# A change to a kernel

A Trainium2 kernel in raw Bass. Each change is traced through the code before it is run; then its result is given, and at the end why.

## The inputs

From the reference program:

~~~python
kernel_name = 'mk_xattn_ffn_d2_seqx_r4_0d88ba'
~~~

The reference program's inputs, by name, type and shape:

~~~text
x: float32 [16, 256, 256]
ctx_1024: float32 [16, 120, 256]
L0_ffn_w_gate: float32 [1024, 256]
L0_ffn_w_up: float32 [1024, 256]
L0_ffn_w_down: float32 [256, 1024]
L1_xattn_Wq1: float32 [256, 512]
L1_xattn_Wk1: float32 [256, 512]
L1_xattn_Wv1: float32 [256, 512]
L1_xattn_Wk2: float32 [256, 512]
L1_xattn_Wv2: float32 [256, 512]
L1_xattn_Wo: float32 [512, 256]
L1_xattn_bo: float32 [256]
L1_ffn_phi_w: float32 [2048, 256]
L1_ffn_phi_b: float32 [2048]
L1_ffn_expert_w: float32 [64, 256, 256]
L1_ffn_expert_b: float32 [64, 256]
~~~

## The kernel

This version passes the check below. Parts that the changes do not touch are left out, as marked.

~~~python
from contextlib import ExitStack
import concourse.bass as bass
from concourse import mybir
ALU = mybir.AluOpType
ACT = mybir.ActivationFunctionType
F32 = mybir.dt.float32
F16 = mybir.dt.float16
BF16 = mybir.dt.bfloat16
AX = mybir.AxisListType
P = 128
B, S, D = 16, 256, 256
T = B * S // P
DC = D // P
I = 120
INNER = 1024
HEADS, DH = 8, 64
HD = HEADS * DH
KEYS = S + I
NE, PS = 64, 32
# ... lines 20 to 25 stand in the diff
LANES = 8
STEPS = I + BLK - 1
UNROLL = 6
class Steps:
    def __init__(self, eng, sem):
        self.eng, self.sem, self.n = eng, sem, 0
    def did(self, ins):
        ins.then_inc(self.sem, 1)
        self.n = self.n + 1
    def seen(self):
        self.eng.wait_ge(self.sem, self.n)
    def then(self, ins):
        self.did(ins)
        self.seen()
    def rounds(self, start, i, each):
        self.n = start + i * each
# ... lines 42 to 52 left out
    own.then(dve.scalar_tensor_tensor(out=var, in0=var, scalar=1.0 / D, in1=tmp, op0=ALU.mult, op1=ALU.add))
# ... lines 54 to 59 left out
def staged(eng, n, *stages, unroll=2):
    deepest = max(lag for lag, _ in stages)
    head = -(-(deepest + unroll) // unroll) * unroll
    def static(j):
        for lag, body in stages:
            b = j - lag
            if 0 <= b < n:
                body(b, b % unroll, b // unroll, b >= unroll)
    for j in range(head):
        static(j)
    with eng.Fori(head // unroll, n // unroll) as i:
        for at in range(unroll):
            for lag, body in stages:
                body(unroll * i + (at - lag), (at - lag) % unroll, i + (at - lag) // unroll, True)
    for j in range(n, n + deepest):
        static(j)
def late(b, least):
    return not isinstance(b, int) or b >= least
def block_width(k):
    return min(BW, S - k * BW)
def program(nc, x, ctx, ctxT, w_gateT, w_upT, w_downT, wq1, wk1, wv1, wk2, wv2, wo, bo, phiT, phi_b,
            expert_w, expert_b, ident_c, lane_start_c, path_end_c, head_sel_c, consts, out, stop):
    cost_d = nc.dram_tensor("cost_d", [B, I, S], F32, kind="Internal").ap()
    path_d = nc.dram_tensor("path_d", [B, I, S], F32, kind="Internal").ap()
    with ExitStack() as top:
        resid = top.enter_context(nc.sbuf_tensor("resid", [P, T, D], F32))
        ident = top.enter_context(nc.sbuf_tensor("ident", [P, P], F32))
        psum = top.enter_context(nc.psum_tensor("psum", [P, 8, 512], F32))
        ps = [psum[:, i, :] for i in range(8)]
        mv = top.enter_context(nc.sbuf_tensor("mv", [P, T, 2], F32))
# ... lines 90 to 100 stand in the diff
        done = top.enter_context(nc.semaphore("out_written"))
        with nc.Block() as block:
            @block.sync
            def _(sp):
                sp.dma_start(out.rearrange("b (h p) d -> p (b h) d", p=P), resid[:]).then_inc(done, 16)
                sp.wait_ge(done, 16)
# ... lines 107 to 113 left out
def rstd_of(own, dve, roots, nth, var, root, rstd, tmp):
    var_ready, root_ready = roots
# ... lines 116 to 118 left out
    own.then(dve.reciprocal(rstd, root))
    own.then(dve.tensor_tensor(tmp, rstd, rstd, ALU.mult))
# ... lines 121 to 127 stand in the diff
        def sem(name):
            return c.enter_context(nc.semaphore(name))
        ones = sb("ones", [P, I])
# ... lines 131 to 133 left out
        xn = sb("xn", [P, 2, 2, D])
        xnT = sb("xnT", [P, 2, DC, S])
# ... lines 136 to 141 stand in the diff
        d2 = sb("d2", [P, 2, S])
        root = sb("root", [P, 2, S])
        dist = sb("dist", [P, 2, S])
        cost = sb("cost", [P, STEPS, BW])
        acc = sb("acc", [P, STEPS + 1, BW + 1])
        row = sb("row", [P, 2, BW + 1])
        least = sb("least", [P, BW])
        pick = sb("pick", [P, STEPS, 2, BW], BF16)
        left = sb("left", [P, STEPS, BW + 1], BF16)
        tie = sb("tie", [P, STEPS, BW], BF16)
        marks = sb("marks", [P, 2, BW + 1])
# ... lines 153 to 160 stand in the diff
        ones_set, cost_set = sem("ones_set"), sem("cost_set")
        xn_ready, xnT_psum, xnT_ready = sem("xn_ready"), sem("xnT_psum"), sem("xnT_ready")
        dots_psum, aa_ready, d2_ready, root_ready, dist_ready = (
            sem("dots_psum"), sem("aa_ready"), sem("d2_ready"), sem("root_ready"), sem("dist_ready"))
        cost_out, cost_in = [sem(f"cost_out{n}") for n in range(2)], sem("cost_in")
        row_ready, row_saved, mark_ready, mark_saved = (
# ... lines 167 to 172 stand in the diff
        def skewed_costs(eng, half):
            eng.wait_ge(cost_set, 1)
            for par in range(2):
                eng.wait_ge(cost_out[par], 16 * B // 2)
            for k in range(half, BLK, 2):
                w = block_width(k)
                eng.dma_start(cost[BLK - 1 - k:P:LANES, k:k + I, 0:w],
                              cost_d[:, :, k * BW:k * BW + w]).then_inc(cost_in, 16)
        def store_paths(eng, half):
            eng.wait_ge(mark_saved, STEPS)
            for k in range(half, BLK, 2):
                w = block_width(k)
                eng.dma_start(path_d[:, :, k * BW:k * BW + w],
                              path[BLK - 1 - k:P:LANES, k:k + I, 0:w]).then_inc(path_out, 16)
        with nc.Block() as block:
            @block.sync
            def _(sp):
                for q in range(4):
                    sp.dma_start(resid[:, 8 * q:8 * q + 8, :],
                                 x.rearrange("b (h p) d -> p (b h) d", p=P)[:, 8 * q:8 * q + 8, :]).then_inc(x_in, 16)
                sp.dma_start(ident[:], ident_c).then_inc(consts_in, 16)
                sp.dma_start(row[:, 0, 0:1], lane_start_c).then_inc(start_in, 16)
                sp.dma_start(inflow[:], path_end_c).then_inc(start_in, 16)
                sp.dma_start(ctx_all[:], ctx.rearrange("b i d -> i b d")).then_inc(ctx_in, 16)
                def load(b, par, r, again):
                    if again:
                        sp.wait_ge(dots_psum, b - 1)
# ... lines 200 to 205 stand in the diff
                    sp.dma_start(masks[:, QB * n:QB * (n + 1), :],
                                 path_d[QB * n:QB * (n + 1)].rearrange("b i s -> i b s")).then_inc(mask_in[n], 16)
            @block.gpsimd
            def _(pool):
                pool.memset(cost[:], BIG).then_inc(cost_set, 1)
                def store(b, par, r, again):
# ... lines 212 to 217 stand in the diff
                pe.wait_ge(ones_set, 1)
                def turn(b, par, r, again):
# ... lines 220 to 225 left out
                def products(b, par, r, again):
                    pe.wait_ge(ctxT_in[par], (r + 1) * 16)
                    pe.wait_ge(xnT_ready, (b + 1) * 2)
                    if again:
                        pe.wait_ge(d2_ready, b - 1)
# ... lines 231 to 248 left out
            def _(act):
                rstd_root(act, roots, 1, mv[:, :, 1], rroot[:])
                def transposed(b, par, r, again):
                    act.wait_ge(xnT_psum, b + 1)
                    act.activation(xnT[:, par].rearrange("p c s -> p (c s)"), xt_ps[par], ACT.Copy).then_inc(xnT_ready, 1)
                    act.activation(xsq[:, par].rearrange("p c s -> p (c s)"), xt_ps[par], ACT.Square).then_inc(xnT_ready, 1)
                def square_root(b, par, r, again):
                    if again:
                        act.wait_ge(dist_ready, b - 1)
                    act.wait_ge(d2_ready, b + 1)
                    act.activation(root[0:I, par, :], d2[0:I, par, :], ACT.Sqrt).then_inc(root_ready, 1)
                staged(act, B, (0, transposed), (1, square_root))
                skewed_costs(act, 1)
                act.wait_ge(row_ready, 1)
                act.activation(acc[:, 0, :], row[:, 0, :], ACT.Copy).then_inc(row_saved, 1)
                with act.Fori(0, STEPS // UNROLL) as i:
                    for n in range(UNROLL):
                        act.wait_ge(row_ready, UNROLL * i + n + 2)
                        act.activation(acc[:, UNROLL * i + n + 1, :], row[:, 1 - n % 2, :], ACT.Copy).then_inc(row_saved, 1)
                with act.Fori(0, STEPS // UNROLL) as i:
                    for n in range(UNROLL):
                        act.wait_ge(mark_ready, UNROLL * i + n + 1)
                        act.activation(path[:, STEPS - 1 - n - UNROLL * i, :], marks[:, n % 2, 1:], ACT.Copy).then_inc(mark_saved, 1)
                store_paths(act, 1)
            @block.vector
            def _(dve):
                own = Steps(dve, dve_steps)
                dve.memset(ones[:], 1.0).then_inc(ones_set, 1)
                dve.wait_ge(x_in, 64)
# ... lines 278 to 283 left out
                def normalise(b, par, r, again):
                    if again:
                        dve.wait_ge(xnT_psum, b - 1)
                    for h in range(2):
                        t = 2 * b + h
                        dve.tensor_scalar(xn[:, par, h, :], resid[:, t, :], mv[:, t, 0:1], rstd[:, bass.ds(t, 1)],
                                          ALU.subtract, ALU.mult).then_inc(xn_ready, 1)
                sums, newton = Steps(dve, sum_steps), Steps(dve, newton_steps)
                dve.wait_ge(ctx_in, 16)
                for b in range(B):
                    if b:
                        dve.wait_ge(aa_ready, b)
                    dve.tensor_tensor_reduce(csq[:], ctx_all[:, b, :], ctx_all[:, b, :], 1.0, 0.0,
                                             ALU.mult, ALU.add, aa[:, b:b + 1]).then_inc(aa_ready, 1)
                dve.wait_ge(aa_ready, B)
                def squares(b, par, rnd, again):
                    sums.rounds(0, b, 2)
                    dve.wait_ge(dots_psum, b + 1)
                    s = scr[0:I, 0, :]
                    sums.then(dve.tensor_scalar(s, dot_ps[par][0:I, S:2 * S], aa[:, bass.ds(b, 1)], None, ALU.add))
                    sums.then(dve.scalar_tensor_tensor(out=s, in0=dot_ps[par][0:I, 0:S], scalar=-2.0, in1=s,
                                                       op0=ALU.mult, op1=ALU.add))
                    dve.tensor_scalar(d2[0:I, par, :], s, 0.0, None, ALU.max).then_inc(d2_ready, 1)
                def distances(b, par, rnd, again):
                    newton.rounds(0, b, 5)
                    d, r, s, y = (d2[0:I, par, :], root[0:I, par, :], scr[0:I, 1, :], scr[0:I, 2, :])
                    dve.wait_ge(d2_ready, b + 1)
# ... lines 311 to 313 left out
                    newton.did(dve.tensor_tensor(s, r, r, ALU.mult))
                    newton.then(dve.tensor_scalar(y, r, 1e-18, 2.0, ALU.max, ALU.mult))
                    newton.did(dve.tensor_tensor(s, d, s, ALU.subtract))
                    newton.then(dve.reciprocal(y, y))
                    newton.then(dve.tensor_tensor(s, s, y, ALU.mult))
# ... lines 319 to 325 stand in the diff
                dve.wait_ge(start_in, 32)
                own.seen()
# ... lines 328 to 348 left out
                dve.wait_ge(row_saved, STEPS + 1)
# ... lines 350 to 380 left out
                def add(b, par, r, again):
                    dve.wait_ge(gathered, b + 1)
                    both = resid[:, bass.ds(2 * b, 2), :].rearrange("p h d -> p (h d)")
                    dve.tensor_tensor(both, both, xt_ps[par], ALU.add).then_inc(resid_ready, 1)
                    hold(dve, resid_ready, b + 1)
# ... lines 386 to 399 stand in the diff
        identb = sb("f_identb", [P, P], BF16)
        wabs = sb("wabs", [P, 3])
# ... lines 402 to 412 left out
        h = sb("f_h", [P, 2, INNER])
        hr = sb("f_hr", [P, 2, INNER])
        hq = sb("f_hq", [P, 2, INNER], BF16)
        hqT = sb("f_hqT", [P, 2, INNER], BF16)
        magic = sb("f_magic", [P, 1])
# ... lines 418 to 424 stand in the diff
        hr_ready, hq_ready, hq_psum, hqT_ready = sem("hr_ready"), sem("hq_ready"), sem("hq_psum"), sem("hqT_ready")
        down_psum, resid_new, magic_set = sem("down_psum"), sem("resid_new"), sem("magic_set")
        a_steps, b_steps = sem("f_a_steps"), sem("f_b_steps")
        gate_ps = psum[:, 0:2, :].rearrange("p a n -> p (a n)")
        up_ps = psum[:, 2:4, :].rearrange("p a n -> p (a n)")
        xq_ps = psum[:, 4, :].bitcast(BF16)
# ... lines 431 to 441 stand in the diff
                    if again:
                        pool.wait_ge(hq_psum, b - 1)
                    pool.wait_ge(hr_ready, b + 1)
                    pool.tensor_tensor(hq[:, par, :], hr[:, par, :], magic[:].to_broadcast([P, INNER]),
                                       ALU.subtract).then_inc(hq_ready, 1)
                pool.memset(magic[:], ROUND).then_inc(magic_set, 1)
                pool.wait_ge(magic_set, 1)
                pairs(pool, T, settle)
            @block.tensor
            def _(pe):
                pe.wait_ge(w_ones, 1)
                pe.wait_ge(setup, 4)
                pe.matmul(psum[:, 7, 0:3], ones[:], wabs[:], start=True, stop=True).then_inc(w_sums, 1)
# ... lines 455 to 486 left out
            def _(act):
                rstd_root(act, roots, 2, mv[:, :, 1], rroot[:])
                def first(b, par, r, again):
                    act.wait_ge(xq_psum, b + 1)
                    act.activation(xqT[:, par, :], xq_ps[:, 0:D], ACT.Copy).then_inc(xqT_ready, 1)
                    act.wait_ge(wide_psum, b + 1)
                    act.activation(silu[:, par, :], gate_ps, ACT.Silu, scale=ad[:, par, 0:1]).then_inc(silu_ready, 1)
                def second(b, par, r, again):
                    act.wait_ge(hq_psum, b + 1)
                    act.activation(hqT[:, par, :], hq_ps, ACT.Copy).then_inc(hqT_ready, 1)
                staged(act, T, (0, first), (1, second))
            @block.vector
            def _(dve):
# ... lines 500 to 507 stand in the diff
                dve.wait_ge(w_sums, 1)
                one.then(dve.tensor_scalar(wmean[:], psum[:, 7, 0:3], 1.0 / (D * INNER), 1e-5, ALU.mult, ALU.max))
                one.then(dve.reciprocal(wscale[:], wmean[:]))
                for n in range(3):
                    one.then(dve.tensor_scalar(w_t[n][:], w_f[n][:], wscale[:, n:n + 1], ROUND, ALU.mult, ALU.add))
# ... lines 513 to 515 left out
                def quantise(b, par, r, again):
# ... lines 517 to 528 left out
                    dve.tensor_scalar(xq[:, par, :], xr[:, par, :], ROUND, 127.0, ALU.subtract, ALU.min).then_inc(xq_ready, 1)
# ... lines 530 to 542 left out
                def add(b, par, r, again):
                    dve.wait_ge(down_psum, b + 1)
                    dve.scalar_tensor_tensor(out=resid[:, b, :], in0=down_ps[par], scalar=hd[:, par, :], in1=resid[:, b, :],
                                             op0=ALU.mult, op1=ALU.add).then_inc(resid_new, 1)
# ... lines 547 to 557 stand in the diff
        def sb(name, shape, dt=F32):
# ... lines 559 to 566 stand in the diff
        sel = sb("sel", [2 * HEADS, HEADS * P], BF16)
        identb = sb("identb", [P, P], BF16)
        rstd, rtmp, rroot = sb("rstd", [P, T]), sb("rtmp", [P, T]), sb("rroot", [P, T])
        xn = sb("xn", [P, 2, 2, D])
        xTh, xTl = sb("xTh", [P, DC, S], F16), sb("xTl", [P, DC, S], F16)
# ... lines 572 to 578 left out
        shiftT = sb("shiftT", [2 * HEADS, 2, S], BF16)
        probs = sb("probs", [P, 2, 2 * KT, S])
# ... lines 581 to 587 stand in the diff
        xn_ready, xt_psum, xTh_ready, xTl_ready = sem("xn_ready"), sem("xt_psum"), sem("xTh_ready"), sem("xTl_ready")
        q_psum, k_psum, v_psum, qh_ready, kh_ready = sem("q_psum"), sem("k_psum"), sem("v_psum"), sem("qh_ready"), sem("kh_ready")
# ... lines 590 to 597 left out
        simA_ps = psum[:, 3:5, 0:KEYS]
        pv_ps = psum[:, 5, 0:4 * VW].rearrange("p (g n) -> p g n", n=VW)
        bank = [psum[:, 6, :], psum[:, 7, :]]
        shift_ps = psum[:, 3, :].bitcast(BF16)[0:2 * HEADS, 0:S]
# ... lines 602 to 609 stand in the diff
                sp.dma_start(sel_f[:], head_sel_c).then_inc(w_in, 16)
                def load(b, par, r, again):
                    if again:
                        sp.wait_ge(cTl_ready, b - 1)
                    sp.dma_start(ctxTb[:, par], ctxT[b].rearrange("(c p) i -> p c i", p=P)).then_inc(ctx_in[par], 16)
# ... lines 615 to 640 stand in the diff
                        pe.wait_ge(bank_free[0], 5 * b)
                    if late(b, 3):
# ... lines 643 to 648 left out
                def product(dst, lhs, rhs, last=True):
                    for k in range(DC):
                        for n, (a, c) in enumerate(((0, 0), (0, 1), (1, 0))):
                            ins = pe.matmul(dst, lhs(a, k), rhs(c, k), start=(k == 0 and n == 0), stop=(k == DC - 1 and n == 2))
# ... lines 653 to 660 stand in the diff
                        pe.wait_ge(bank_free[1], 5 * b)
                    for n in range(2):
# ... lines 663 to 683 left out
                def turn_output(b, par, r, again):
                    pe.wait_ge(o_ready, PAIRS * (b + 1))
                    for g in range(2):
                        pe.wait_ge(bank_free[g], 5 * (min(b + 3, B) if isinstance(b, int) else b + 3))
# ... lines 688 to 715 left out
                def score(b, par, h, j):
                    lane, m = slice(64 * (h % 2), 64 * (h % 2) + 64), h // 2
                    slot = SLOT[h % 2][j]
                    dst = unit_ps[slot // 2][0:rows[j], (slot % 2) * S:(slot % 2 + 1) * S]
# ... lines 720 to 722 left out
                    pe.matmul(dst, kh[lane, par, m, keys], ql[lane, par, m, :], start=False, stop=False)
                    return pe.matmul(dst, kl[lane, par, m, keys], qh[lane, par, m, :], start=False, stop=True)
                def unit_free(b, p, n):
                    if late(UNITS * b + 3 * p + n, 3):
                        pe.wait_ge(exp_ready, UNITS * b + 3 * p + n - 2)
# ... lines 728 to 733 stand in the diff
                        unit_free(b, p, 0)
                        score(b, par, 2 * p, 0)
# ... lines 736 to 772 left out
                    heads += [(1, values(p - 1))] * (p > 0) + [(2, turn_output)] * (p == 1)
                staged(pe, B, (0, turn), (1, shifts), (2, values(PAIRS - 1)), (0, project), *heads)
# ... lines 775 to 780 stand in the diff
                    act.wait_ge(ctx_in[par], 16 * (r + 1))
                    act.activation(cTh[:, par], ctxTb[:, par], ACT.Copy).then_inc(cTh_ready, 1)
                    act.wait_ge(xt_psum, b + 1)
                    act.activation(xTh[:].rearrange("p c s -> p (c s)"), bank[0], ACT.Copy).then_inc(xTh_ready, 1)
                def projected(b, par, r, again):
                    for n in range(2):
                        act.wait_ge(q_psum, 2 * b + n + 1)
                        act.activation(qh[:, par, 2 * n:2 * n + 2, :].rearrange("p m s -> p (m s)"), bank[1 - n],
                                       ACT.Copy, scale=1.0 / WS).then_inc(qh_ready, 1)
                    for m in range(HEADS // 2):
                        act.wait_ge(k_psum, 4 * b + m + 1)
                        act.activation(kh[:, par, m, :], bank[1 - m % 2][:, 0:KEYS], ACT.Copy, scale=1.0 / WS).then_inc(kh_ready, 1)
                    if late(b, 2):
                        act.wait_ge(pv_psum, PAIRS * (b - 1))
                    for j in range(KT):
                        act.wait_ge(v_psum, KT * b + j + 1)
                        act.activation(v[0:rows[j], par, j, :, 0:DH],
                                       bank[1 - j % 2][0:rows[j], :].rearrange("p (h d) -> p h d", d=DH),
                                       ACT.Copy, scale=1.0 / WS).then_inc(bank_free[1 - j % 2], 1)
                def turned_output(b, par, r, again):
                    for n in range(2):
                        act.wait_ge(oT_psum, 2 * b + n + 1)
                        act.activation(oT[:, 2 * n:2 * n + 2, :].rearrange("p m s -> p (m s)"), bank[n], ACT.Copy).then_inc(oT_ready, 1)
# ... lines 804 to 813 left out
                def shifted(b, par, r, again):
                    act.wait_ge(shift_psum, b + 1)
                    act.activation(shiftT[:, par, :], shift_ps, ACT.Copy).then_inc(shiftT_ready, 1)
                exps = [(1, exponentials(p)) for p in range(PAIRS)]
                staged(act, B, (0, turned), (1, shifted), (0, projected), *exps[:2], (2, turned_output), *exps[2:])
            @block.vector
            def _(dve):
                own = Steps(dve, own_steps)
                dve.memset(v[:, :, :, :, DH:VW], 1.0).then_inc(setup, 1)
# ... lines 823 to 830 stand in the diff
                    for h in range(2):
                        dve.tensor_scalar(xn[:, par, h, :], resid[:, 2 * b + h, :], mv[:, 2 * b + h, 0:1],
                                          rstd[:, bass.ds(2 * b + h, 1)], ALU.subtract, ALU.mult).then_inc(xn_ready, 1)
                def less(out, psum_of, high):
                    return dve.scalar_tensor_tensor(out=out, in0=psum_of, scalar=1.0 / WS, in1=high, op0=ALU.mult, op1=ALU.subtract)
                def low_x(b, par, r, again):
                    dve.wait_ge(xTh_ready, b + 1)
                    flat = [x[:].rearrange("p c s -> p (c s)") for x in (xTh, xTl)]
                    dve.tensor_tensor(flat[1], bank[0], flat[0], ALU.subtract).then_inc(xTl_ready, 1)
# ... lines 840 to 854 left out
                def split(b, par, r, again):
# ... lines 856 to 860 left out
                    dve.scalar_tensor_tensor(out=shift[:, par, :, HEADS:], in0=top[:, par], scalar=-1.0,
                                             in1=shift[:, par, :, 0:HEADS], op0=ALU.mult, op1=ALU.subtract).then_inc(shift_ready, 1)
                def normal(p):
                    def body(b, par, r, again):
# ... lines 865 to 869 left out
                        for u in range(2):
                            ins = dve.tensor_tensor(o[:, par, :, (2 * p + u) * DH:(2 * p + u + 1) * DH],
# ... lines 872 to 888 left out
def moe(nc, psum, resid, mv, stats, ident, roots, phiT, phi_b, expert_w, expert_b, consts, out):
    PHI = 64.0
    Q = 4
    QS = SLOTS // Q
    QE = NE // Q
    ST = SLOTS // P
# ... lines 895 to 897 left out
    GW = GT * P
    with ExitStack() as outer:
        def sb(name, shape, dt=F32):
            return outer.enter_context(nc.sbuf_tensor("m_" + name, shape, dt))
        def sem(name):
            return outer.enter_context(nc.semaphore("m_" + name))
# ... lines 904 to 922 left out
        LT = 3
# ... lines 924 to 928 left out
        with nc.Block() as block:
            @block.sync
            def _(sp):
                sp.dma_start(selC_f[:], consts["selC"]).then_inc(c_in, 16)
                sp.dma_start(sel_sum[:], consts["sel_sum"]).then_inc(c_in, 16)
                rows = out.rearrange("b (h p) d -> p (b h) d", p=P)
                def store(b, par, r, again):
                    sp.wait_ge(y_added, 2 * b + 2)
                    sp.dma_start(rows[:, bass.ds(GT * b, GT), :], resid[:, bass.ds(GT * b, GT), :]).then_inc(stored, 16)
                pairs(sp, G, store)
                sp.wait_ge(stored, 16 * G)
            @block.tensor
            def _(pe):
                pe.wait_ge(c_in, 32)
                pe.wait_ge(selC_ready, 1)
                def logits(s):
                    def body(b, par, r, again):
                        if late(ST * b + s, LT):
                            pe.wait_ge(ex_ready, ST * b + s - LT + (2 if par == 0 and s < 2 else 1))
                        dst, slots, toks = lt_ps[(ST * par + s) % LT], slice(s * P, (s + 1) * P), bass.ds(GW * b, GW)
# ... lines 949 to 952 left out
                        pe.matmul(dst, selC[:], shiftC[:, toks], start=False, stop=True).then_inc(lt_psum, 1)
# ... lines 954 to 978 left out
            def _(act):
                def exponential(s):
                    def body(b, par, r, again):
                        act.wait_ge(lt_psum, ST * b + s + 1)
                        if late(b, 2):
                            act.wait_ge(cl_ready, ST * (b - 2) + s + 1)
                        act.activation(e[:, par, s, :], lt_ps[(ST * par + s) % LT], ACT.Exp, bias=phib_col[:, s:s + 1],
                                       scale=1.0 / PHI).then_inc(ex_ready, 1)
                    return body
                def high(s):
                    def body(b, par, r, again):
                        act.wait_ge(norm_ready, ST * b + s + 1)
                        if late(ST * b + s, 4):
                            act.wait_ge(y_step, ST * b + s - 3)
                        act.activation(ch[:, s % 4, :], e[:, par, s, :], ACT.Copy).then_inc(ch_ready, 1)
                    return body
                steps = []
                for s in range(ST):
                    steps += [behind(3, s, high), (0, exponential(s))]
                staged(act, G, *steps)
            @block.gpsimd
            def _(pool):
                def low(s):
                    def body(b, par, r, again):
                        pool.wait_ge(ch_ready, ST * b + s + 1)
                        pool.tensor_tensor(cl[:, s % 4, :], e[:, par, s, :], ch[:, s % 4, :], ALU.subtract).then_inc(cl_ready, 1)
                    return body
                staged(pool, G, *[(0, low(s)) for s in range(ST)])
            @block.vector
            def _(dve):
                dve.wait_ge(c_in, 32)
                dve.tensor_copy(selC[:], selC_f[:]).then_inc(selC_ready, 1)
                def accumulate(s):
                    def body(b, par, r, again):
# ... lines 1013 to 1020 left out
                        ins = dve.tensor_tensor(total[:, s % 2, :], before, e[:, par, s, :], ALU.add)
                        ins.then_inc(tot_ready, 2 if s == 1 else 1)
                    return body
                def normalise(s):
# ... lines 1025 to 1041 left out
def gather_slots(nc, psum, resid, mv, stats, ident, roots, phiT, phi_b, expert_w, expert_b, consts,
                 xTh, xTl, ph, pl, shiftC, phib_col, yh, yl, PHI, Q, QS, QE, ST, EP):
    with ExitStack() as c:
        def sb(name, shape, dt=F32):
            return c.enter_context(nc.sbuf_tensor("g_" + name, shape, dt))
        def sem(name):
            return c.enter_context(nc.semaphore("g_" + name))
        slots_in = sb("slots_in", [P, DC, SLOTS])
        cmax = sb("cmax", [P, T, Q, PS])
        with ExitStack() as c1:
            def sb1(name, shape, dt=F32):
                return c1.enter_context(nc.sbuf_tensor("g_" + name, shape, dt))
# ... lines 1054 to 1071 left out
            w_in, parts_in, setup = sem("w_in"), sem("parts_in"), sem("setup")
# ... lines 1073 to 1085 left out
            with nc.Block() as block:
                @block.sync
                def _(sp):
                    sp.dma_start(phi_f[:], phiT.rearrange("(c p) n -> p c n", p=P)).then_inc(w_in, 16)
                    sp.dma_start(pb_row, phi_b).then_inc(w_in, 16)
                    sp.dma_start(selD_f[:], consts["selD"]).then_inc(w_in, 16)
                    sp.dma_start(phib_col[:], consts["phi_b_col"]).then_inc(w_in, 16)
                    sp.wait_ge(parts_ready, 3)
                    for n in range(3):
                        sp.dma_start(pb3[n:n + 1, :], pb_parts[n]).then_inc(parts_in, 16)
                @block.tensor
                def _(pe):
# ... lines 1098 to 1106 left out
                    pe.wait_ge(setup, 3)
                    pe.wait_ge(phi_ready, 2)
                    pe.wait_ge(parts_in, 48)
                    with pe.Fori(0, Q) as q:
                        def logits(t, slot, r, again):
# ... lines 1112 to 1114 left out
                            dst, toks, cols = log_ps[slot], bass.ds(t * P, P), bass.ds(q * QS, QS)
# ... lines 1116 to 1119 left out
                            pe.matmul(dst, ones3[:], pb3[:, cols], start=False, stop=True).then_inc(log_psum, 1)
# ... lines 1121 to 1126 left out
                        def gather(t, slot, r, again):
# ... lines 1128 to 1132 left out
                            for k in range(DC):
                                high = xh[:, t, k * P:(k + 1) * P]
# ... lines 1135 to 1145 left out
                def _(act):
                    rstd_root(act, roots, 4, mv[:, :, 1], rroot[:])
                    def highs(b, par, r, again):
                        hold(act, xn_ready, b + 1)
                        act.activation(xh[:, b, :], xn[:, par, :], ACT.Copy).then_inc(xh_ready, 1)
                        hold(act, x_psum, b + 1)
                        act.activation(xTh[:, :, bass.ds(b * P, P)], x_ps[par].rearrange("p (c t) -> p c t", c=DC),
                                       ACT.Copy).then_inc(xTh_ready, 1)
                    pairs(act, T, highs)
                    with act.Fori(0, Q) as q:
                        def take_tops(t, slot, r, again):
                            act.wait_ge(spT_psum, T * q + t + 1)
                            act.activation(spT[:, slot % 2, :], spT_ps[0:2 * QE, 0:P], ACT.Copy).then_inc(spT_ready, 1)
# ... lines 1159 to 1164 left out
                        def high(t, slot, r, again):
# ... lines 1166 to 1169 left out
                            act.activation(dh[:, slot, :], e[:, slot, :], ACT.Copy).then_inc(dh_ready, 1)
                        staged(act, T, (0, take_tops), (0, exponential), (1, high), unroll=4)
                @block.gpsimd
                def _(pool):
                    with pool.Fori(0, Q) as q:
                        def product(t, slot, r, again):
                            u = T * q + t
                            pool.wait_ge(einv_ready, u + 1)
                            pool.tensor_tensor(e[:, slot, :].rearrange("p (n s) -> p n s", s=PS),
                                               e[:, slot, :].rearrange("p (n s) -> p n s", s=PS),
                                               einv[:, slot % 2, :].unsqueeze(2).to_broadcast([P, QE, PS]),
                                               ALU.mult).then_inc(dn_ready, 1)
                        def low(t, slot, r, again):
                            pool.wait_ge(dh_ready, T * q + t + 1)
                            pool.tensor_tensor(dl[:, slot, :], e[:, slot, :], dh[:, slot, :], ALU.subtract).then_inc(dl_ready, 1)
                        staged(pool, T, (0, product), (1, low), unroll=4)
                @block.vector
                def _(dve):
                    own = Steps(dve, own_steps)
                    dve.sem_inc(slot_taken, 1)
                    dve.memset(ones3[:], 1.0).then_inc(setup, 1)
                    dve.tensor_copy(identb[:], ident[:]).then_inc(setup, 1)
                    moments(own, dve, stats, mv, rtmp[:])
                    rstd_of(own, dve, roots, 4, mv[:, :, 1], rroot[:], rstd[:], rtmp[:])
                    def parts(b, par, r, again):
# ... lines 1195 to 1198 left out
                        dve.tensor_scalar(xn[:, par, :], resid[:, b, :], mv[:, b, 0:1], rstd[:, bass.ds(b, 1)],
                                          ALU.subtract, ALU.mult).then_inc(xn_ready, 1)
# ... lines 1201 to 1252 left out
def experts(nc, psum, ident, roots, slots_in, cmax, expert_w, expert_b, consts, shiftC, yh, yl, Q, ST, EP):
    RING = 4
    with ExitStack() as c:
        def sb(name, shape, dt=F32):
            return c.enter_context(nc.sbuf_tensor("x_" + name, shape, dt))
        def sem(name):
            return c.enter_context(nc.semaphore("x_" + name))
# ... lines 1260 to 1274 left out
        w_in = [sem(f"w_in{n}") for n in range(RING)]
        b_in, setup, own_steps = sem("b_in"), sem("setup"), sem("own_steps")
# ... lines 1277 to 1281 left out
        with nc.Block() as block:
            @block.sync
            def _(sp):
                sp.dma_start(esel[:], consts["esel"]).then_inc(b_in, 16)
                def load(s, slot, r, again):
                    if late(s, RING):
                        sp.wait_ge(y_psum, s - RING + 1)
                    sp.dma_start(bias[:, slot, :], expert_b[bass.ds(EP * s, EP), :]).then_inc(w_in[slot], 16)
                    for j in range(EP):
                        sp.dma_start(w[:, slot, j], expert_w[EP * s + j].rearrange("(c p) n -> p c n", p=P)).then_inc(w_in[slot], 16)
                staged(sp, ST, (0, load), unroll=RING)
            @block.tensor
            def _(pe):
# ... lines 1295 to 1331 left out
            def _(act):
# ... lines 1333 to 1362 left out
            def _(dve):
# ... lines 1364 to 1378 left out
                def normalise(s, par, r, again):
# ... lines 1380 to 1389 left out
def kernel(**inputs):
# ... lines 1391 to 1398 left out
    arrays = {
# ... lines 1400 to 1408 left out
        "head_sel_c": np.kron(np.tile(np.eye(HEADS, dtype=f32), (2, 1)), np.ones((1, P), f32)),
# ... lines 1410 to 1427 left out
~~~

## The check

Each version is built for the chip and then run in the instruction-level simulator with its race detector on. The run must end, and the outputs must be finite and agree with the reference within bounds. A version can fail by a data race, a semaphore race, a deadlock, NaN or inf, wrong values, a read of memory that it has not written, or a refusal by the build. The simulator fills memory that was never written with NaN and refuses most reads of bytes that still belong to an earlier tile. The race detector takes semaphore waits and drains, with what follows from them, as order. Queue order serves between TensorE's matmuls and transposes, except in the row-tile case below; on another engine it does not order a compute instruction's write after an earlier compute instruction's read, whatever the distance. It also counts as data races, when nothing orders them, two engines on one PSUM bank and 32-partition quadrant, reads included; two matmuls from different row tiles of one tiling mode into one bank and quadrant; and two Pool instructions in which different Q7 cores both read or both write the same 16 partitions, the cores being counted from each operand's start partition. A wait on an engine's compute instruction covers its earlier compute instructions. Most reads of SBUF or PSUM bytes last written under another tensor's name are refused, padding included.

## Change 1, to the kernel above

~~~diff
--- before.py
+++ after.py
@@ -20,6 +20,7 @@
 SLOTS = NE * PS
 LN_EPS = 1e-5
 BIG = 1e30
+WS = 64.0
 ROUND = 12582912.0
 BLK = 7
 BW = 37
@@ -90,11 +91,18 @@
         stats = top.enter_context(nc.sbuf_tensor("stats", [P, T, 6], F32))
         x_in = top.enter_context(nc.semaphore("x_in"))
         roots = [top.enter_context(nc.semaphore(name)) for name in ("var_ready", "std_ready")]
-        align(nc, ps, resid, mv, stats, ident, roots, x_in, x, ctx, ctxT, ident_c, lane_start_c, path_end_c, cost_d, path_d)
-        if stop != 1:
-            ffn(nc, psum, resid, mv, stats, ident, roots, w_gateT, w_upT, w_downT)
-        if stop not in (1, 2):
-            attention(nc, psum, resid, mv, stats, ident, roots, ctxT, wq1, wk1, wv1, wk2, wv2, wo, bo, head_sel_c)
+        with ExitStack() as for_attention:
+            w_parts = [[for_attention.enter_context(nc.sbuf_tensor(f"w_{n}_{part}", [P, DC, HD], F16)) for part in "hl"]
+                       for n in range(5)]
+            with ExitStack() as for_ffn:
+                w_f = [for_ffn.enter_context(nc.sbuf_tensor(f"w{n}_f", [P, DC * INNER], F32)) for n in range(3)]
+                w_in = for_ffn.enter_context(nc.semaphore("ffn_w_in"))
+                align(nc, ps, resid, mv, stats, ident, roots, x_in, x, ctx, ctxT, ident_c, lane_start_c, path_end_c,
+                      cost_d, path_d, (w_gateT, w_upT, w_downT), w_f, w_in, (wq1, wk1, wv1, wk2, wv2), w_parts)
+                if stop != 1:
+                    ffn(nc, psum, resid, mv, stats, ident, roots, w_f, w_in)
+            if stop not in (1, 2):
+                attention(nc, psum, resid, mv, stats, ident, roots, ctxT, w_parts, wo, bo, head_sel_c)
         if stop == 0:
             moe(nc, psum, resid, mv, stats, ident, roots, phiT, phi_b, expert_w, expert_b, consts, out)
             return
@@ -121,7 +129,8 @@
     own.then(dve.tensor_tensor(tmp, tmp, var, ALU.mult))
     own.then(dve.tensor_scalar(tmp, tmp, -0.5, 1.5, ALU.mult, ALU.add))
     own.then(dve.tensor_tensor(rstd, rstd, tmp, ALU.mult))
-def align(nc, ps, resid, mv, stats, ident, roots, x_in, x, ctx, ctxT, ident_c, lane_start_c, path_end_c, cost_d, path_d):
+def align(nc, ps, resid, mv, stats, ident, roots, x_in, x, ctx, ctxT, ident_c, lane_start_c, path_end_c, cost_d, path_d,
+          ffn_w, w_f, w_in, attention_w, w_parts):
     with ExitStack() as c:
         def sb(name, shape, dt=F32):
             return c.enter_context(nc.sbuf_tensor(name, shape, dt))
@@ -136,6 +145,7 @@
         xsq = sb("xsq", [P, 2, DC, S])
         ctx_all = sb("ctx_all", [I, B, D])
         ctxTb = sb("ctxTb", [P, 2, DC, I])
+        w_stage = sb("w_stage", [P, DC, HD])
         csq = sb("csq", [I, D])
         scr = sb("scr", [P, 3, S])
         aa = sb("aa", [I, B])
@@ -153,8 +163,8 @@
         flow = sb("flow", [P, 2, BW + 2])
         inflow = sb("inflow", [P, BW + 1])
         edge = sb("edge", [P, 1])
-        path = sb("path", [P, STEPS, BW])
-        masks = sb("masks", [I, B, S])
+        path = cost
+        masks = acc[0:I].rearrange("p s w -> p (s w)")[:, 0:B * S].rearrange("p (b s) -> p b s", s=S)
         QB = B // 4
         consts_in, start_in, ctx_in = sem("consts_in"), sem("start_in"), sem("ctx_in")
         ctxT_in = [sem(f"ctxT_in{n}") for n in range(2)]
@@ -167,6 +177,7 @@
             sem("row_ready"), sem("row_saved"), sem("mark_ready"), sem("mark_saved"))
         path_out, mask_in, gathered, resid_ready = (
             sem("path_out"), [sem(f"mask_in{n}") for n in range(4)], sem("gathered"), sem("resid_ready"))
+        stage_in, stage_steps = sem("stage_in"), sem("stage_steps")
         dve_steps, sum_steps, newton_steps = sem("dve_steps"), sem("sum_steps"), sem("newton_steps")
         xt_ps = [ps[0], ps[1]]
         dot_ps = [ps[2], ps[3]]
@@ -200,6 +211,9 @@
                     sp.dma_start(ctxTb[:, par], ctxT[b].rearrange("(c p) i -> p c i", p=P)).then_inc(ctxT_in[par], 16)
                 pairs(sp, B, load)
                 skewed_costs(sp, 0)
+                for f, src in zip(w_f, ffn_w):
+                    rows = src.shape[0] // P
+                    sp.dma_start(f[:].rearrange("p (c n) -> p c n", c=rows), src.rearrange("(c p) n -> p c n", p=P)).then_inc(w_in, 16)
                 store_paths(sp, 0)
                 sp.wait_ge(path_out, 16 * BLK)
                 for n in range(4):
@@ -212,6 +226,15 @@
                     pool.wait_ge(dist_ready, b + 1)
                     pool.dma_start(cost_d[b], dist[0:I, par, :]).then_inc(cost_out[par], 16)
                 pairs(pool, B, store)
+                own = Steps(pool, stage_steps)
+                for n, (src, (high, low)) in enumerate(zip(attention_w, w_parts)):
+                    if n:
+                        own.seen()
+                    pool.dma_start(w_stage[:], src.rearrange("(c p) n -> p c n", p=P)).then_inc(stage_in, 16)
+                    pool.wait_ge(stage_in, 16 * (n + 1))
+                    own.then(pool.tensor_scalar(w_stage[:], w_stage[:], WS, None, ALU.mult))
+                    own.then(pool.tensor_copy(high[:], w_stage[:]))
+                    own.did(pool.tensor_tensor(low[:], w_stage[:], high[:], ALU.subtract))
             @block.tensor
             def _(pe):
                 pe.wait_ge(consts_in, 16)
@@ -319,7 +342,7 @@
                     if again:
                         dve.wait_ge(cost_out[par], 16 * rnd)
                     dve.tensor_tensor(dist[0:I, par, :], r, s, ALU.add).then_inc(dist_ready, 1)
-                staged(dve, B, (0, normalise), (1, squares), (2, distances))
+                staged(dve, B, (0, normalise), (2, squares), (3, distances))
                 own.n = start
                 own.did(dve.memset(row[:, 0, 1:], BIG))
                 own.did(dve.memset(row[:, 1, :], BIG))
@@ -386,14 +409,13 @@
                     for h in range(2):
                         dve.bn_stats(stats[:, 2 * b + h, :], resid[:, 2 * b + h, :])
                 pairs(dve, B, add)
-def ffn(nc, psum, resid, mv, stats, ident, roots, w_gateT, w_upT, w_downT):
+def ffn(nc, psum, resid, mv, stats, ident, roots, w_f, w_in):
     KC = INNER // P
     with ExitStack() as c:
         def sb(name, shape, dt=F32):
             return c.enter_context(nc.sbuf_tensor(name, shape, dt))
         def sem(name):
             return c.enter_context(nc.semaphore(name))
-        w_f = [sb(f"w{n}_f", [P, DC * INNER]) for n in range(3)]
         w_t = [sb(f"w{n}_t", [P, DC * INNER]) for n in range(3)]
         w_q = [sb(f"w{n}_q", [P, DC * INNER], BF16) for n in range(3)]
         ones = sb("f_ones", [P, P])
@@ -418,7 +440,6 @@
         hmax = sb("f_hmax", [P, 2, 1])
         hs = sb("f_hs", [P, 2, 1])
         hd = sb("f_hd", [P, 2, 1])
-        w_in = [sem(f"w_in{n}") for n in range(3)]
         setup, w_ones, w_sums, w_ready = sem("f_setup"), sem("w_ones"), sem("w_sums"), sem("w_ready")
         xq_ready, xq_psum, xqT_ready = sem("xq_ready"), sem("xq_psum"), sem("xqT_ready")
         wide_psum, silu_ready, h_ready = sem("wide_psum"), sem("silu_ready"), sem("h_ready")
@@ -431,11 +452,6 @@
         hq_ps = psum[:, 5, :].bitcast(BF16)
         down_ps = [psum[:, 6, 0:D], psum[:, 7, 0:D]]
         with nc.Block() as block:
-            @block.sync
-            def _(sp):
-                sp.dma_start(w_f[0][:].rearrange("p (c n) -> p c n", c=DC), w_gateT.rearrange("(c p) n -> p c n", p=P)).then_inc(w_in[0], 16)
-                sp.dma_start(w_f[1][:].rearrange("p (c n) -> p c n", c=DC), w_upT.rearrange("(c p) n -> p c n", p=P)).then_inc(w_in[1], 16)
-                sp.dma_start(w_f[2][:].rearrange("p (c n) -> p c n", c=KC), w_downT.rearrange("(c p) n -> p c n", p=P)).then_inc(w_in[2], 16)
             @block.gpsimd
             def _(pool):
                 def settle(b, par, r, again):
@@ -500,8 +516,8 @@
                 one, two = Steps(dve, a_steps), Steps(dve, b_steps)
                 dve.memset(ones[:], 1.0).then_inc(w_ones, 1)
                 dve.tensor_copy(identb[:], ident[:]).then_inc(setup, 1)
+                dve.wait_ge(w_in, 48)
                 for n in range(3):
-                    dve.wait_ge(w_in[n], 16)
                     dve.tensor_reduce(wabs[:, n:n + 1], w_f[n][:], AX.X, ALU.add, apply_absolute_value=True).then_inc(setup, 1)
                 moments(one, dve, stats, mv, rtmp[:])
                 rstd_of(one, dve, roots, 2, mv[:, :, 1], rroot[:], rstd[:], rtmp[:])
@@ -547,11 +563,10 @@
                     hold(dve, resid_new, b + 1)
                     dve.bn_stats(stats[:, b, :], resid[:, b, :])
                 staged(dve, T, (0, quantise), (1, product), (2, add))
-def attention(nc, psum, resid, mv, stats, ident, roots, ctxT, wq1, wk1, wv1, wk2, wv2, wo, bo, head_sel_c):
+def attention(nc, psum, resid, mv, stats, ident, roots, ctxT, w_parts, wo, bo, head_sel_c):
     VW = DH + 1
     PAIRS = HEADS // 2
     UNITS = 3 * PAIRS
-    WS = 64.0
     KT = DC + 1
     rows = [P, P, I]
     with ExitStack() as c:
@@ -559,8 +574,6 @@
             return c.enter_context(nc.sbuf_tensor("t_" + name, shape, dt))
         def sem(name):
             return c.enter_context(nc.semaphore("t_" + name))
-        w_f = [sb(f"w_f{n}", [P, DC, HD]) for n in range(5)]
-        w_parts = [[sb(f"w_{n}_{part}", [P, DC, HD], F16) for part in "hl"] for n in range(5)]
         wo_sb = sb("wo", [P, HD // P, D])
         bo_sb = sb("bo", [P, 2, D])
         sel_f = sb("sel_f", [2 * HEADS, HEADS * P])
@@ -581,7 +594,7 @@
         rsum = sb("rsum", [P, 2, 4])
         o = sb("o", [P, 2, 2, HD])
         oT = sb("oT", [P, HD // P, S])
-        w_in, setup, weights_ready = sem("w_in"), sem("setup"), sem("weights_ready")
+        w_in, setup = sem("w_in"), sem("setup")
         ctx_in = [sem(f"ctx_in{n}") for n in range(2)]
         cTh_ready, cTl_ready, biased = sem("cTh_ready"), sem("cTl_ready"), sem("biased")
         own_steps = sem("own_steps")
@@ -602,8 +615,6 @@
         with nc.Block() as block:
             @block.sync
             def _(sp):
-                for dst, src in zip(w_f, (wq1, wk1, wv1, wk2, wv2)):
-                    sp.dma_start(dst[:], src.rearrange("(c p) n -> p c n", p=P)).then_inc(w_in, 16)
                 sp.dma_start(wo_sb[:], wo.rearrange("(c p) n -> p c n", p=P)).then_inc(w_in, 16)
                 for h in range(2):
                     sp.dma_start(bo_sb[:, h, :], bo).then_inc(w_in, 16)
@@ -615,26 +626,20 @@
                 pairs(sp, B, load)
             @block.gpsimd
             def _(pool):
-                pool.wait_ge(w_in, 16 * 9)
-                for f, (high, low) in zip(w_f, w_parts):
-                    pool.tensor_scalar(high[:], f[:], WS, None, ALU.mult).then_inc(weights_ready, 1)
-                for n, (f, (high, low)) in enumerate(zip(w_f, w_parts)):
-                    pool.tensor_scalar(f[:], f[:], WS, None, ALU.mult).then_inc(weights_ready, 1)
-                for n, (f, (high, low)) in enumerate(zip(w_f, w_parts)):
-                    pool.wait_ge(weights_ready, 6 + n)
-                    pool.tensor_tensor(low[:], f[:], high[:], ALU.subtract).then_inc(weights_ready, 1)
                 def split_context(b, par, r, again):
                     if again:
                         pool.wait_ge(v_psum, KT * (b - 1))
                     pool.wait_ge(cTh_ready, b + 1)
                     pool.tensor_tensor(cTl[:, par], ctxTb[:, par], cTh[:, par], ALU.subtract).then_inc(cTl_ready, 1)
+                    if not late(b, 1):
+                        pool.wait_ge(w_in, 16 * 4)
                     pool.wait_ge(xn_ready, 2 * b + 2)
                     pool.tensor_tensor(resid[:, bass.ds(2 * b, 2), :], resid[:, bass.ds(2 * b, 2), :], bo_sb[:],
                                        ALU.add).then_inc(biased, 1)
                 pairs(pool, B, split_context)
             @block.tensor
             def _(pe):
-                pe.wait_ge(setup, 3)
+                pe.wait_ge(setup, 2)
                 def turn(b, par, r, again):
                     pe.wait_ge(xn_ready, 2 * b + 2)
                     if late(b, 1):
@@ -653,8 +658,6 @@
                     return ins
                 def project(b, par, r, again):
                     xT, cT = (xTh, xTl), (cTh, cTl)
-                    if not late(b, 1):
-                        pe.wait_ge(weights_ready, 15)
                     pe.wait_ge(xTh_ready, b + 1)
                     pe.wait_ge(xTl_ready, b + 1)
                     if late(b, 1):
@@ -728,6 +731,8 @@
                 def scores_first(p):
                     def body(b, par, r, again):
                         if p == 0:
+                            if not late(b, 1):
+                                pe.wait_ge(setup, 3)
                             pe.wait_ge(bank_free[0], 5 * b + 5)
                             pe.wait_ge(bank_free[1], 5 * b + 5)
                             pe.wait_ge(shiftT_ready, b + 1)
@@ -775,6 +780,8 @@
             @block.scalar
             def _(act):
                 rstd_root(act, roots, 3, mv[:, :, 1], rroot[:])
+                act.wait_ge(w_in, 16 * 4)
+                act.activation(sel[:], sel_f[:], ACT.Copy).then_inc(setup, 1)
                 def turned(b, par, r, again):
                     if again:
                         act.wait_ge(v_psum, KT * (b - 1))
@@ -823,8 +830,6 @@
                 dve.tensor_copy(identb[:], ident[:]).then_inc(setup, 1)
                 moments(own, dve, stats, mv, rtmp[:])
                 rstd_of(own, dve, roots, 3, mv[:, :, 1], rroot[:], rstd[:], rtmp[:])
-                dve.wait_ge(w_in, 16 * 9)
-                dve.tensor_copy(sel[:], sel_f[:]).then_inc(setup, 1)
                 def normalise(b, par, r, again):
                     if again:
                         dve.wait_ge(xt_psum, b - 1)
~~~

### Trace

1. Hunks in order.
 - `WS = 64.0` becomes global.
 - `program` allocates ten F16 `w_parts`, three `w_f` and `ffn_w_in` ahead of `align`.
 - `align` gains `w_stage`, `path = cost`, `masks` as a view of `acc`, and sems `stage_in`, `stage_steps`.
 - SP loads `w_f` in `align`; Pool scales and splits the attention weights there.
 - DVE staging goes from lags 0, 1, 2 to 0, 2, 3.
 - `ffn` loses its loads and waits `w_in` 48 once.
 - `attention` loses its weight loads and `weights_ready`; `sel` is copied on ACT; `setup` is waited at 2, then 3; `w_in` totals 64.

2. Space. Top: 32768 + 512 + 256 + 768 = 34304. `w_parts`: 10 x 2048 = 20480. `w_f`: 3 x 8192 = 24576. The printed tiles of `align` come to about 122200. The sum is near 201500 bytes plus three left-out lines, against about 212992 usable by the Trainium skill's SBUF page. Roughly 11 KB of margin, so it fits unless those lines hide a large tile.

3. `path = cost`. Both are `[P, STEPS, BW]`, 126 x 37. ACT writes `path[:, STEPS - 1 - n - UNROLL * i, :]` after `mark_ready`. Could DVE still be reading a cost row? DVE uses costs in the forward rows and marks come later on the same engine; a wait on a mark covers the earlier DVE instructions, and through them `cost_in`. The backward lines are left out, but the printed `pick`, `left`, `tie` serve that pass. `store_paths` waits `mark_saved` 126, all rows. Closed as far as printed.

4. `masks` on `acc`. 127 x 38 = 4826 elements hold 16 x 256 = 4096. The mask loads follow `sp.wait_ge(path_out, 16 * BLK)`, hence every mark, hence the DVE reads of `acc`. ACT's last `acc` write precedes its path loop. Same tensor name, written by DMA under `mask_in`. Closed.

5. Pool weights. n=0: DMA, wait 16, scale (step 1, waited), copy to `high` (step 2, waited), subtract to `low` (step 3). n=1: `own.seen()` waits 3 before the DMA overwrites `w_stage`, then `stage_in` 32. n=4: seen 12, wait 80. One DMA is in flight per wait. All operands are SBUF and start at partition 0, so Pool access is legal. Values match the old route: scale in fp32, round to F16, subtract. The readers are in a later block.

6. `w_f`. `rows` is 2, 2, 8; each view is 2048 wide. Three DMAs give 48, and DVE waits the full 48 before `tensor_reduce`. Closed.

7. Attention `setup`. Increments: DVE memset, DVE `identb`, ACT `sel`. Can `pe.wait_ge(setup, 2)` be met by memset plus `sel`? ACT runs `rstd_root(act, roots, 3, ...)` first, which needs DVE's variance, issued after both DVE increments. So ACT's is the third. The body of `rstd_root` is left out, but it cannot take the root without `var_ready`. PE waits 3 at b=0, p=0 before the scores that read `sel`; that also covers `wo_sb`, since ACT had waited `w_in` 64 (wo 1, bo 2, sel 1). Pool waits 64 before `bo_sb`. Closed.

8. Lags in `align`. head = ceil((3+2)/2)*2 = 6, Fori(3, 8), then j = 16..18. DVE step j runs `normalise(j)`, `squares(j-2)`, `distances(j-3)`. Deadlock? `squares(b)` at step b+2 needs `products(b)`, which needs `transposed(b)`, behind `square_root(b-2)`, which needs `squares(b-2)` at step b and `distances(b-4)` at step b-1. All earlier. At the end, `distances(15)` runs at step 18 after `square_root(15)`. No cycle.

9. Hazards of the new lags. `squares` and `distances` keep their distance of one, so `d2`, `root`, `dist` keep their relations. `normalise` has shifted relative to both. The shared scratch is `s = scr[0:I, 0, :]`, the same slot for every b. Its last reader in `squares(b)` is `dve.tensor_scalar(d2[0:I, par, :], s, 0.0, None, ALU.max).then_inc(d2_ready, 1)`, with no wait of its own. Its next writer is the first instruction of `squares(b+1)`, after only `dve.wait_ge(dots_psum, b + 2)` in that body's terms. What orders the write after the read?

10. Middle trip, b=5. `squares(5)` at step 7 is followed by `distances(4)`, whose `newton.then` waits on DVE instructions later than the read. That covers it before `squares(6)`. Closed.

11. First trip, b=0. Step 2: `normalise(2)`, `squares(0)`; no distances, since b = -1. Step 3: `normalise(3)`, then `squares(1)` writes `s`. DVE waits between: `xnT_psum` 2 and `dots_psum` 2. The first is `turn(1)`, fed by `normalise(1)`, before `squares(0)`. The second is `products(1)`: `ctxT_in[1]` 16, `xnT_ready` 4, and no `d2_ready` wait, as `again` is false at b=1. `xnT_ready` 4 is ACT's `transposed(1)`, issued before `square_root(0)`. None of these reaches `d2_ready` 1.

12. How was it closed before? With the old lag, `squares(0)` stood at step 1 and `normalise(2)` after it at step 2. PE's staging is left out, but with `turn(2)` ahead of `products(1)`, `dots_psum` 2 implied `xn_ready` of `normalise(2)`, which covered `squares(0)`. A products lag of 2 would have deadlocked the old version, as `squares(0)` would wait on `turn(2)`. Now `normalise(2)` precedes `squares(0)`, and `normalise(3)` feeds only `turn(3)`, after `products(1)`. The chain is gone.

13. Does DVE queue order serve? The check says that queue order does not order a write after an earlier read outside TensorE, whatever the distance. So the read in `squares(0)` and the write in `squares(1)` on `scr` slot 0 are unordered.

14. Weighing. Aliases, weight splitting, `setup` and space close on printed lines. The lag change leaves one unordered pair on `scr`, met on every schedule early in `align`. The remaining doubt is an unseen wait in `turn` or `products`. The forecast is a data race.

Verdict before the run: it fails with a data race (chance of passing: 22 in 100).

### Result

The version failed with a data race.

~~~text
RaceCondition: Single-core race (core 0)
WRITE(scr) without proper synchronization with prior op READ(scr) which is DVE instruction #87, but this WRITE is only synchronized with DVE instructions through #86.
Prior Instruction I-668 : DVE TensorScalarPtr wait:S[sum_steps]>=2 out=[dt.float32@d2_set:[[512, 120], [1, 256]]] in=[dt.float32@scr_set:[[768, 120], [1, 256]], 0] op0=AluOpType.max reverse0=False op1=AluOpType.bypass reverse1=False apply_transpose=False is_tensor_scalar_addr=False is_scalar_tensor_tensor=False is_tensor_tensor_scan=False negate_second_output=False  update:S[d2_ready]++1
Current Instruction I-673 : DVE TensorScalarPtr wait:S[dots_psum]>=2 out=[dt.float32@scr_set:[[768, 120], [1, 256]]] in=[dt.float32@psum_set+1792:[[4096, 120], [1, 256]], dt.float32@aa_set+1:[[16, 120], [1, 1]]] op0=AluOpType.add reverse0=False op1=AluOpType.bypass reverse1=False apply_transpose=False is_tensor_scalar_addr=False is_scalar_tensor_tensor=False is_tensor_tensor_scan=False negate_second_output=False  update:S[sum_steps]++1
~~~

## Trying a fix

Step 11 of the trace found this fault. The READ is I-668, the max of `squares(0)` that raises `d2_ready` to 1 (DVE instruction #87); the WRITE is I-673, the first add of `squares(1)`, synchronized only through #86. A wait on `d2_ready` before the write supplies the order.

~~~diff
--- before.py
+++ after.py
@@ -322,4 +322,6 @@
                 def squares(b, par, rnd, again):
                     sums.rounds(0, b, 2)
+                    if late(b, 1):
+                        dve.wait_ge(d2_ready, b)
                     dve.wait_ge(dots_psum, b + 1)
                     s = scr[0:I, 0, :]
~~~

Before `squares(b)` writes `scr` slot 0, DVE now waits for the max of `squares(b - 1)`, which stands earlier in its own stream, so no cycle arises. The next increment of `d2_ready` follows the wait. Space and counts stay as they are. Slots 1 and 2 keep their old order between rounds, including the last two. The remaining risk is a second fault in the aliases of `cost` and `acc` or in the left-out lines. Chance of passing: 84 in 100.

The patched version passed the check.

The run confirms that the wait removes the race and that no second fault was hidden behind it; the patched version was not run on a chip. The patch cures the fault. It gives up only the freedom to start `squares(1)` before the `max` has finished: every later `squares(b)` already follows waits in `distances(b - 2)` that cover that read. The forecast on slots 1 and 2 leans on left-out lines of `distances`. No other printed place needs the same wait.

## Why change 1 failed

The check's own rule decides: queue order on DVE does not order a write after an earlier read. Before the change, the order likely came through `turn(2)`, fed by `normalise(2)`, as PE's staging is left out.

Harm on a chip is unclear. The Trainium skill's VectorE page says the next op waits for the pipe to empty, yet starts earlier where not held; the stale case that it measures is a read-after-write.

The trace in hindsight. Steps 11 to 13 decided it, and they hold: they name the very pair in the message. The constants recount: `acc` holds 4826 elements against 4096, `stage_in` ends at 80, `setup` reaches 3, head is 6. Step 2 rested on three left-out lines, steps 3 and 7 on the unseen backward pass and `rstd_root`, step 12 on PE's unprinted staging. The first result settles the doubt about an unseen wait in `turn` or `products`: none carried the order. The pass of the patched version settles space, aliases, weight splitting and the `setup` counts for the check.

To carry over. When the lags of a software pipeline change, recheck every buffer slot that a later trip reuses, above all scratch with one slot for all trips, and above all in the first trips: a wait that ordered its reuse through another stage may now cover only instructions before the last read.
